# A change to a kernel

A Trainium2 kernel in Tile for eight cores. Each change is traced through the code before it is run; then its result is given, and at the end why.

## The inputs

From the reference program:

~~~python
kernel_name = 'mk_seq_postln_d1_jaxref_r4_c802eb'
_drawn_inputs = setup_float32
def setup_float32(seed: int=0):
    np.random.seed(seed)
    _w = jnp.asarray
    def _L0_attn_setup():
        import jax, jax.numpy as jnp
        import numpy as np
        import math
        D_MODEL = 512
        NUM_HEADS = 16
        HEAD_DIM = D_MODEL // NUM_HEADS
        key = jax.random.key(0)
        k_x, k_wqkv, k_bqkv, k_wo, k_bo = jax.random.split(key, 5)
        B, S = (2, 512)
        scale = 1.0 / math.sqrt(D_MODEL)
        return {'x': jax.random.normal(k_x, (B, S, D_MODEL), dtype=jnp.float32), 'w_qkv': jax.random.normal(k_wqkv, (3 * D_MODEL, D_MODEL), dtype=jnp.float32) * scale, 'b_qkv': jax.random.normal(k_bqkv, (3 * D_MODEL,), dtype=jnp.float32) * 0.01, 'w_out': jax.random.normal(k_wo, (D_MODEL, D_MODEL), dtype=jnp.float32) * scale, 'b_out': jax.random.normal(k_bo, (D_MODEL,), dtype=jnp.float32) * 0.01}
    _L0_attn_in = _L0_attn_setup()
    def _L0_ffn_setup():
        import jax, jax.numpy as jnp
        import numpy as np
        @jax.custom_vjp
        def ste_sign(x):
            return jnp.sign(x)
        def _ste_fwd(x):
            return (jnp.sign(x), None)
        def _ste_bwd(_, g):
            return (g,)
        ste_sign.defvjp(_ste_fwd, _ste_bwd)
        D_MODEL = 512
        D_HIDDEN = 2048
        key = jax.random.key(0)
        k_x, k_up, k_dn = jax.random.split(key, 3)
        x = jax.random.normal(k_x, (2, 512, D_MODEL), dtype=jnp.float32)
        up_weight = jax.random.normal(k_up, (D_HIDDEN, D_MODEL), dtype=jnp.float32) * 0.02
        down_weight = jax.random.normal(k_dn, (D_MODEL, D_HIDDEN), dtype=jnp.float32) * 0.02
        up_scale = jnp.ones((D_HIDDEN,), dtype=jnp.float32)
        down_scale = jnp.ones((D_MODEL,), dtype=jnp.float32)
        output_scale = jnp.ones((1,), dtype=jnp.float32)
        return {'x': x, 'up_weight': up_weight, 'down_weight': down_weight, 'up_scale': up_scale, 'down_scale': down_scale, 'output_scale': output_scale}
    _L0_ffn_in = _L0_ffn_setup()
    _d = {'L0_attn_x': _L0_attn_in['x'], 'L0_attn_w_qkv': _L0_attn_in['w_qkv'], 'L0_attn_b_qkv': _L0_attn_in['b_qkv'], 'L0_attn_w_out': _L0_attn_in['w_out'], 'L0_attn_b_out': _L0_attn_in['b_out'], 'L0_ffn_up_weight': _L0_ffn_in['up_weight'], 'L0_ffn_down_weight': _L0_ffn_in['down_weight'], 'L0_ffn_up_scale': _L0_ffn_in['up_scale'], 'L0_ffn_down_scale': _L0_ffn_in['down_scale'], 'L0_ffn_output_scale': _L0_ffn_in['output_scale']}
    _x0 = _d['L0_attn_x']
    _d['L0_attn_x'] = jax.random.normal(jax.random.fold_in(jax.random.key(0), 1), (2, 1024, 512), dtype=_x0.dtype)
    del _x0
    return _d
def setup_float32(seed=0):
    import zlib
    import numpy as np
    out = dict(_drawn_inputs(seed))
    spreads = {'L0_ffn_up_scale': (1.0, 0.2), 'L0_ffn_down_scale': (1.0, 0.2)}
    factors = {'L0_attn_b_qkv': 6.112, 'L0_attn_b_out': 6.961}
    for name, (base, spread) in spreads.items():
        noise = np.random.default_rng([zlib.crc32(name.encode()), seed]).standard_normal(out[name].shape)
        drawn = base * np.exp(spread * noise) if base else spread * noise
        out[name] = jnp.asarray(drawn.astype(out[name].dtype))
    for name, factor in factors.items():
        out[name] = (out[name] * factor).astype(out[name].dtype)
    return out
def setup_inputs():
    return {k: jnp.asarray(v).astype(jnp.bfloat16) for k, v in setup_float32(0).items()}
~~~

## The kernel

This version passes the check below.

~~~python
import math
import concourse.bass as bass
import concourse.tile as tile
from concourse import mybir
from concourse.libnrt import (
    PhysicalAddress,
    get_dma_mask_from_physical,
    logical_to_physical_core_id,
)
F32 = mybir.dt.float32
BF16 = mybir.dt.bfloat16
ACT = mybir.ActivationFunctionType
ALU = mybir.AluOpType
ENG = mybir.EngineType
T = 1024
HD = 32
EPS = 1e-5
DN0, WSZ = 2048, 4096
NORM2 = 60.0 * math.sqrt(HD)
def input_shard_spec():
    four = ("core_b", "hbm")
    return {
        "L0_attn_x": ("core_a", None, None),
        "L0_attn_w_out": (None, four),
        "L0_ffn_up_weight": (four, None),
        "L0_ffn_down_weight": (None, four),
        "L0_ffn_up_scale": (four,),
    }
def _phys(arm, rank):
    lg = arm.logical - arm.logical % 8 + rank
    return logical_to_physical_core_id(lg, arm.node_id_4, trn_type="TRN2")
def _transfers(arm, jobs):
    me = _phys(arm, arm.logical % 8)
    b = arm.logical % 8 // 4 * 4
    places = {_phys(arm, b + i) for i in range(4)}
    taken, out = 0, []
    for e, moves, per, sem in jobs:
        pd = me ^ e
        assert pd in places
        free = get_dma_mask_from_physical(me, pd) & ~taken
        mine = [i for i in range(16) if free >> i & 1][:per]
        assert len(mine) == per
        mask = sum(1 << i for i in mine)
        taken |= mask
        pa = PhysicalAddress.from_phys(pd)
        pieces = [
            ([src], [bass.Dst(dst, rid=pa.rid, pnc=pa.pnc, write_sem=sem)]) for src, dst in moves
        ]
        if len(pieces) == 1:
            (srcs, (dst,)) = pieces[0]
            out.append(bass.RemoteDMATransfer(dma_engine_mask=mask, src=srcs[0], dst=dst))
        else:
            out.append(bass.RemoteDMATransfer(dma_engine_mask=mask, pieces=pieces))
    return out
def _to_root(arm, src, dst, per, sem):
    me, pd = _phys(arm, arm.logical % 8), _phys(arm, 0)
    free = get_dma_mask_from_physical(me, pd)
    mask = sum(1 << i for i in [i for i in range(16) if free >> i & 1][:per])
    pa = PhysicalAddress.from_phys(pd)
    return [
        bass.RemoteDMATransfer(
            dma_engine_mask=mask, src=src,
            dst=bass.Dst(dst, rid=pa.rid, pnc=pa.pnc, write_sem=sem),
        )
    ]
def kernel(tc, ins, outs):
    nc = tc.nc
    x = ins["L0_attn_x"]
    wqkv = ins["L0_attn_w_qkv"]
    bqkv = ins["L0_attn_b_qkv"]
    wo = ins["L0_attn_w_out"]
    bo = ins["L0_attn_b_out"]
    up = ins["L0_ffn_up_weight"]
    dn = ins["L0_ffn_down_weight"]
    ups = ins["L0_ffn_up_scale"]
    dns = ins["L0_ffn_down_scale"]
    osc = ins["L0_ffn_output_scale"]
    out = outs[0]
    POOL = [ENG.Pool]
    scale = 1.0 / math.sqrt(HD)
    with (
        tc.sbuf_pool(name="const", bufs=1) as cp,
        tc.sbuf_pool(name="work", bufs=2) as wp,
        tc.psum_pool(name="pss", bufs=2) as pS,
        tc.psum_pool(name="pso", bufs=1) as pO,
        tc.psum_pool(name="pst", bufs=2) as pT,
        tc.manual_schedule(engines={ENG.PE, ENG.Activation, ENG.DVE, ENG.Pool, ENG.SP}),
    ):
        nc.scalar.preload_act_table_set("natural_log_exp_and_others")
        xn = cp.tile([128, 8, 512], BF16, name="xn")
        xv = x[0].rearrange("(t p) d -> p t d", p=128)
        wn = cp.tile([128, 3, 512], BF16, name="wn")
        upn = cp.tile([128, 4, 512], BF16, name="upn")
        dnn = cp.tile([128, 4, 512], BF16, name="dnn")
        won = cp.tile([128, 4, 128], BF16, name="won")
        bqk = cp.tile([128, 2], BF16, name="bqk")
        bv = cp.tile([128, 128], BF16, name="bv")
        bot = cp.tile([128, 512], BF16, name="bot")
        ost = cp.tile([128, 1], BF16, name="ost")
        xr = cp.tile([128, 2, 512], BF16, name="xr")
        usb = cp.tile([128, 512], BF16, name="usb")
        dsb = cp.tile([128, 512], BF16, name="dsb")
        pid = nc.sync.partition_id()
        g = pid % 4
        nc.scalar.dma_start(out=xn[:, 0:2, :], in_=xv[:, 0:2, :])
        nc.scalar.dma_start(out=xn[:, 2:4, :], in_=xv[:, 2:4, :])
        nc.sync.dma_start(
            out=wn[:], in_=wqkv[:].rearrange("(i e) d -> e i d", i=3)[bass.ds(g * 128, 128)]
        )
        with nc.allow_non_contiguous_dma(reason="small vectors"):
            nc.sync.dma_start(
                out=bqk[:], in_=bqkv[:].rearrange("(i p) -> p i", i=3)[bass.ds(g * 128, 128), 0:2]
            )
        nc.sync.dma_start(
            out=bv[:], in_=bqkv[bass.ds(g * 128 + 1024, 128)].unsqueeze(0).to_broadcast([128, 128])
        )
        nc.sync.dma_start(out=usb[:], in_=ups[:].unsqueeze(0).to_broadcast([128, 512]))
        nc.sync.dma_start(out=dsb[:], in_=dns[:].unsqueeze(0).to_broadcast([128, 512]))
        nc.sync.dma_start(out=xn[:, 4:8, :], in_=xv[:, 4:8, :])
        nc.sync.dma_start(
            out=xr[:], in_=x[0].rearrange("(c q) d -> q c d", c=2)[bass.ds(g * 128, 128)]
        )
        nc.sync.dma_start(out=bot[:], in_=bo[:].unsqueeze(0).to_broadcast([128, 512]))
        nc.sync.dma_start(out=ost[:], in_=osc[:].unsqueeze(0).to_broadcast([128, 1]))
        wrm = cp.tile([128, 512], BF16, name="wrm")
        nc.vector.memset(wrm[:], 0.0)
        ident = cp.tile([128, 128], BF16, name="ident")
        nc.vector.memset(ident[:], 1.0)
        nc.gpsimd.affine_select(
            out=ident[:], in_=ident[:], compare_op=ALU.is_equal, fill=0.0, base=0,
            pattern=[[-1, 128]], channel_multiplier=1,
        )
        cmask = cp.tile([128, 128], BF16, name="cmask")
        nc.vector.memset(cmask[:], 1.0)
        nc.gpsimd.affine_select(
            out=cmask[:], in_=cmask[:], compare_op=ALU.is_ge, fill=0.0, base=0,
            pattern=[[1, 128]], channel_multiplier=-1,
        )
        nc.gpsimd.dma_start(out=upn[:], in_=up[:].rearrange("(i p) d -> p i d", p=128))
        nc.gpsimd.dma_start(out=won[:], in_=wo[:].rearrange("(i p) d -> p i d", p=128))
        nc.gpsimd.dma_start(out=dnn[:], in_=dn[:].rearrange("(i p) h -> p i h", p=128))
        ones = cp.tile([128, 32], BF16, name="ones")
        nc.vector.memset(ones[:], 1.0)
        allones = cp.tile([128, 128], BF16, name="allones")
        nc.gpsimd.memset(allones[:], 1.0)
        nmask = cp.tile([128, 2, 128], BF16, name="nmask")
        nc.gpsimd.memset(nmask[:], 0.0)
        for i, sgn_ in enumerate((1, -1)):
            nc.gpsimd.affine_select(
                out=nmask[:, i, :], in_=nmask[:, i, :], compare_op=ALU.is_ge, fill=-1e30, base=0,
                pattern=[[-sgn_, 128]], channel_multiplier=sgn_,
            )
        fine = [cp.tile([128, 1], BF16, name=f"fine{c}") for c in range(2)]
        hsel = cp.tile([128, 2], F32, name="hsel")
        nc.vector.memset(hsel[:], 0.0)
        for j in range(4):
            nc.vector.memset(hsel[32 * j : 32 * j + 32, j % 2 : j % 2 + 1], 1.0)
        blk = cp.tile([128, 2, 32], BF16, name="blk")
        nc.gpsimd.memset(blk[:], 0.0)
        for i in range(2):
            for j in range(4):
                nc.gpsimd.memset(blk[32 * j : 32 * j + 32, i, 4 * i + j : 4 * i + j + 1], 1.0)
        sq = [cp.tile([128, 2, 512], BF16, name=f"sq{c}") for c in range(2)]
        unsafe = [cp.tile([1, 1], mybir.dt.int32, name=f"unsafe{c}") for c in range(2)]
        epst = cp.tile([128, 1], F32, name="epst")
        nc.vector.memset(epst[:], EPS)
        Wo = cp.tile([128, 512], BF16, name="Wo")
        Wor = cp.tile([128, 3, 512], BF16, name="Wor")
        Wm = cp.tile([128, WSZ], BF16, name="Wm")
        Wr = cp.tile([128, 3, WSZ], BF16, name="Wr")
        OTr = [cp.tile([128, 4, 128], BF16, name=f"OTr{c}") for c in range(2)]
        Fin = [[cp.tile([128, 4, 512], BF16, name=f"Fin{c}{b}") for b in range(2)] for c in range(2)]
        for c in range(2):
            for b in range(2):
                nc.vector.memset(Fin[c][b][:].bitcast(F32), 0.0)
        def W(s, lo, hi):
            return Wm[:, lo:hi] if s == 0 else Wr[:, s - 1, lo:hi]
        def WO(s):
            return Wo[:] if s == 0 else Wor[:, s - 1]
        pw = pS.tile([128, 2, 512], F32, name="pw", tag="S")
        for i in range(8):
            nc.tensor.matmul(pw[:, i % 2, :], lhsT=wrm[:, 0:128], rhs=wrm[:], start=True, stop=True)
        with tc.collective(
            replica_groups=[list(range(8))],
            shared_outs=[Wor[:], Wr[:], OTr[0][:], OTr[1][:], *[Fin[c][b][:] for c in range(2) for b in range(2)]],
            sems=12,
        ) as cc:
            s_a1, s_a2, s_a3, s_b1, s_b2, s_b3, *rest = cc.sems
            s_o, s_f = rest[0:2], [rest[2:4], rest[4:6]]
            xT = cp.tile([128, 4, T], BF16, name="xT")
            wT = cp.tile([128, 4, 384], BF16, name="wT")
            QT = cp.tile([128, T], BF16, name="QT")
            KT = [cp.tile([128, T], BF16, name=f"KT{i}") for i in range(2)]
            V = cp.tile([128, 8, 128], BF16, name="V")
            bqkf = cp.tile([128, 2], F32, name="bqkf")
            Kf = cp.tile([128, T], BF16, name="Kf")
            ostf = cp.tile([128, 1], F32, name="ostf")
            xrf = cp.tile([128, 2, 512], F32, name="xrf")
            def x_transpose(c, pool, tag, engines):
                for h in range(2):
                    p = pool.tile([128, 4, 256], BF16, name="pxt", tag=tag)
                    for t in range(2):
                        for k in range(4):
                            nc.tensor.transpose(
                                p[:, k, t * 128 : t * 128 + 128],
                                xn[:, c * 4 + h * 2 + t, k * 128 : k * 128 + 128],
                                ident[:],
                            )
                    lo = c * 512 + h * 256
                    engines[h](out=xT[:, :, lo : lo + 256], in_=p[:])
                    yield
            def run(gen):
                for _ in gen:
                    pass
            def w_transpose(i, eng):
                p = pT.tile([128, 4, 128], BF16, name="pwt", tag="t")
                for k in range(4):
                    nc.tensor.transpose(p[:, k, :], wn[:, i, k * 128 : k * 128 + 128], ident[:])
                eng(out=wT[:, :, i * 128 : i * 128 + 128], in_=p[:])
            def qk_proj(i, c):
                sl = slice(c * 512, c * 512 + 512)
                p = pT.tile([128, 512], F32, name="pqk", tag="t")
                for k in range(4):
                    nc.tensor.matmul(
                        p[:], lhsT=wT[:, k, i * 128 : i * 128 + 128], rhs=xT[:, k, sl],
                        start=k == 0, stop=k == 3,
                    )
                    if k == 1:
                        yield
                if i == 0:
                    nc.vector.tensor_scalar(
                        out=QT[:, sl], in0=p[:], scalar1=bqkf[:, 0:1], scalar2=None, op0=ALU.add
                    )
                else:
                    nc.vector.tensor_scalar(
                        out=Kf[:, sl], in0=p[:], scalar1=bqkf[:, 1:2], scalar2=None, op0=ALU.add
                    )
                    for h in range(2):
                        nc.vector.tensor_scalar(
                            out=KT[h][:, sl], in0=Kf[:, sl], scalar1=hsel[:, h : h + 1], scalar2=None,
                            op0=ALU.mult,
                        )
                yield
            def v_proj(c):
                p = pT.tile([128, 4, 128], F32, name="pv", tag="t")
                for t in range(4):
                    for k in range(4):
                        nc.tensor.matmul(
                            p[:, t, :], lhsT=xT[:, k, c * 512 + t * 128 : c * 512 + t * 128 + 128],
                            rhs=wT[:, k, 256:384], start=k == 0, stop=k == 3,
                        )
                    if t == 1:
                        yield
                nc.vector.tensor_tensor(
                    out=V[:, c * 4 : c * 4 + 4, :], in0=p[:],
                    in1=bv[:].unsqueeze(1).to_broadcast([128, 4, 128]), op=ALU.add,
                )
                yield
            vcopy, acopy = nc.vector.tensor_copy, nc.scalar.copy
            run(x_transpose(0, pS, "S", (vcopy, acopy)))
            w_transpose(0, vcopy)
            w_transpose(1, acopy)
            w_transpose(2, vcopy)
            nc.vector.tensor_copy(out=bqkf[:], in_=bqk[:])
            sgn = [cp.tile([128, 4, 512], BF16, name=f"sgn{i}") for i in range(2)]
            def sign(i):
                nc.scalar.activation(out=sgn[i][:], in_=(upn, dnn)[i][:], func=ACT.Sign)
            sign(0)
            run(qk_proj(0, 0))
            run(qk_proj(1, 0))
            run(v_proj(0))
            def wo_prep():
                p = pT.tile([128, 4, 128], BF16, name="pwo", tag="t")
                for i in range(4):
                    nc.tensor.transpose(p[:, i, :], won[:, i, :], ident[:])
                nc.vector.tensor_copy(out=Wo[:], in_=p[:].rearrange("p a b -> p (a b)"))
                yield
            def sign_prep(w):
                scl = (usb, dsb)[w]
                for k in range(4):
                    p = pT.tile([128, 4, 128], BF16, name="pup", tag="t")
                    for i in range(4):
                        nc.tensor.transpose(p[:, i, :], sgn[w][:, i, k * 128 : k * 128 + 128], ident[:])
                    nc.vector.tensor_tensor(
                        out=Wm[:, w * DN0 + k * 512 : w * DN0 + k * 512 + 512],
                        in0=p[:].rearrange("p a b -> p (a b)"), in1=scl[:], op=ALU.mult,
                    )
                    yield
            def w_direct(s1, s2, src, dst):
                for arm in tc.SwitchCoreId(POOL):
                    cc.remote_dma_fused(
                        _transfers(
                            arm,
                            [
                                (e, [(a, d[:, e - 1]) for a, d in zip(src, dst)], n, s.sem)
                                for e, s, n in ((2, s2, 10), (1, s1, 6))
                            ],
                        )
                    )
            def w_forward(s3, src):
                for arm in tc.SwitchCoreId(POOL):
                    cc.remote_dma_fused(
                        _transfers(arm, [(1, [(a[:, 1], a[:, 2]) for a in src], 16, s3.sem)])
                    )
            OTs = [cp.tile([128, 512], BF16, name=f"OTs{c}") for c in range(2)]
            steps = [(0, kb) for kb in range(4)] + [(1, kb) for kb in range(8)]
            def squares(i, c):
                src = (QT, Kf)[i][:, c * 512 : c * 512 + 512]
                nc.gpsimd.tensor_tensor(out=sq[c][:, i, :], in0=src, in1=src, op=ALU.mult)
            def bound(c):
                pn = pT.tile([128, 128], F32, name="pn", tag="t")
                for i in range(2):
                    for j in range(4):
                        nc.tensor.matmul(
                            pn[32 * j : 32 * j + 32, :], lhsT=blk[:, i, :],
                            rhs=sq[c][:, i, j * 128 : j * 128 + 128], start=i == 0, stop=i == 1,
                            tile_position=(0, 32 * j),
                        )
                mx = wp.tile([128, 1], F32, name="mx")
                nc.vector.reduce_max(out=mx[:], in_=pn[:], axis=mybir.AxisListType.X)
                nc.vector.tensor_scalar(
                    out=fine[c][:], in0=mx[:], scalar1=NORM2, scalar2=None, op0=ALU.is_le
                )
            def flag(c):
                pc = pT.tile([1, 1], F32, name="pc", tag="t")
                for i in range(c + 1):
                    nc.tensor.matmul(
                        pc[:], lhsT=fine[i][:], rhs=ones[:, 0:1], start=i == 0, stop=i == c
                    )
                nc.vector.tensor_scalar(
                    out=unsafe[c][:], in0=pc[:], scalar1=128.0 * (c + 1) - 0.5, scalar2=None,
                    op0=ALU.is_lt,
                )
                return nc.values_load(
                    unsafe[c][:], engines=[ENG.PE, ENG.Activation, ENG.DVE], min_val=0, max_val=1
                )
            def guarded(c, po, pz):
                nk = (c + 1) * 512
                mrow = wp.tile([128, 4, 4], F32, name="mrow")
                for t in range(4):
                    hi = c * 512 + t * 128 + 128
                    q = c * 512 + t * 128
                    for j in range(4):
                        pr, jj = j % 2, j // 2
                        s = pS.tile([128, 2, 512], F32, name="s", tag="S")
                        row = s[:].rearrange("p a b -> p (a b)")
                        for lo in range(0, hi, 512):
                            top = min(lo + 512, hi)
                            nc.tensor.matmul(
                                row[:, lo:top], lhsT=QT[64 * jj : 64 * jj + 64, q : q + 128],
                                rhs=KT[pr][64 * jj : 64 * jj + 64, lo:top],
                                start=True, stop=top < hi,
                            )
                        nc.tensor.matmul(
                            row[:, q:hi], lhsT=ident[:], rhs=nmask[:, 0, :], start=False, stop=True
                        )
                        nc.vector.reduce_max(
                            out=mrow[:, t, j : j + 1], in_=row[:, 0:hi], axis=mybir.AxisListType.X
                        )
                dg = wp.tile([128, 4, 512], BF16, name="dg", bufs=1)
                for t in range(4):
                    for j in range(4):
                        nc.vector.tensor_scalar(
                            out=dg[:, j, t * 128 : t * 128 + 128], in0=ident[:],
                            scalar1=mrow[:, t, j : j + 1], scalar2=-1.0, op0=ALU.mult, op1=ALU.mult,
                        )
                for kb in range(4 * c + 4):
                    off = max(0, kb - 4 * c) * 128
                    w = 512 - off
                    pt = wp.tile([128, 4, 512], BF16, name="pt", bufs=5)
                    for pr in range(2):
                        s = pS.tile([128, 2, 512], F32, name="s", tag="S")
                        for jj in range(2):
                            j = jj * 2 + pr
                            nc.tensor.matmul(
                                s[:, jj, :w],
                                lhsT=KT[pr][64 * jj : 64 * jj + 64, kb * 128 : kb * 128 + 128],
                                rhs=QT[64 * jj : 64 * jj + 64, c * 512 + off : c * 512 + 512],
                                start=True, stop=False,
                            )
                            nc.tensor.matmul(
                                s[:, jj, :w], lhsT=allones[:], rhs=dg[:, j, off:],
                                start=False, stop=kb < 4 * c,
                            )
                            if kb >= 4 * c:
                                nc.tensor.matmul(
                                    s[:, jj, :128], lhsT=ident[:], rhs=nmask[:, 1, :],
                                    start=False, stop=True,
                                )
                        nc.scalar.activation(
                            out=pt[:, pr * 2 : pr * 2 + 2, :w], in_=s[:, :, :w], func=ACT.Exp,
                            scale=scale,
                        )
                    pv(c, kb, pt, po, pz)
            def scores(c, kb, pt, pr):
                off = max(0, kb - 4 * c) * 128
                w = 512 - off
                s = pS.tile([128, 2, 512], F32, name="s", tag="S")
                for jj in range(2):
                    nc.tensor.matmul(
                        s[:, jj, :w], lhsT=KT[pr][64 * jj : 64 * jj + 64, kb * 128 : kb * 128 + 128],
                        rhs=QT[64 * jj : 64 * jj + 64, c * 512 + off : c * 512 + 512],
                        start=True, stop=True,
                    )
                nc.scalar.activation(
                    out=pt[:, pr * 2 : pr * 2 + 2, :w], in_=s[:, :, :w], func=ACT.Exp, scale=scale
                )
            def mask(c, kb, pt):
                if kb >= 4 * c:
                    nc.vector.tensor_tensor(
                        out=pt[:, :, :128], in0=pt[:, :, :128],
                        in1=cmask[:].unsqueeze(1).to_broadcast([128, 4, 128]), op=ALU.mult,
                    )
            def pv(c, kb, pt, po, pz):
                off = max(0, kb - 4 * c) * 128
                w = 512 - off
                last = kb == 4 * c + 3
                for dst, lhs in ((po, None), (pz, ones[:])):
                    for j in range(4):
                        nc.tensor.matmul(
                            dst[32 * j : 32 * j + 32, off:],
                            lhsT=V[:, kb, 32 * j : 32 * j + 32] if lhs is None else lhs,
                            rhs=pt[:, (j % 2) * 2 + j // 2, :w], start=kb == 0, stop=last,
                            tile_position=(0, 32 * j),
                        )
            def normalise(c, po, pz):
                lz = wp.tile([128, 512], F32, name="lz")
                rz = wp.tile([128, 512], F32, name="rz")
                nc.scalar.activation(out=lz[:], in_=pz[:], func=ACT.Ln)
                nc.scalar.activation(out=rz[:], in_=lz[:], func=ACT.Exp, scale=-1.0)
                def finish():
                    nc.vector.tensor_tensor(
                        out=OTs[c][:], in0=po[:], in1=rz[:], op=ALU.mult
                    )
                return finish
            def exchange(c):
                for arm in tc.SwitchCoreId(POOL):
                    b = arm.logical % 8 // 4 * 4
                    me = _phys(arm, arm.logical % 8)
                    rank = {_phys(arm, b + i): i for i in range(4)}
                    cc.remote_dma_fused(
                        _transfers(
                            arm,
                            [
                                (e, [(OTs[c][:, d * 128 : d * 128 + 128], OTr[c][:, e, :])], n, s_o[c].sem)
                                for e, n in ((2, 6), (3, 6), (1, 2), (0, 2))
                                for d in [rank[me ^ e]]
                            ],
                        )
                    )
                cc.wait_inc(s_o[c], 16, acquire=[OTr[c][:]])
            def attention():
                n = len(steps)
                pts, acc, unsafe_c = {}, {}, {}
                for i in range(2):
                    squares(i, 0)
                def pv_step(i):
                    c, kb = steps[i]
                    if kb == 0:
                        acc[c] = (
                            pO.tile([128, 512], F32, name="po", tag="o"),
                            pO.tile([128, 512], F32, name="pz", tag="z"),
                        )
                    pv(c, kb, pts.pop(i), *acc[c])
                pvs = {1: [0], 3: [1, 2], 4: [3], 6: [4, 5], 8: [6, 7], 10: [8, 9]}
                for i in range(n):
                    c, kb = steps[i]
                    pts[i] = wp.tile([128, 4, 512], BF16, name="pt", bufs=5)
                    scores(c, kb, pts[i], 0)
                    scores(c, kb, pts[i], 1)
                    if i == 2:
                        sign(1)
                    for k in pvs.get(i, ()):
                        pv_step(k)
                    if i == 1:
                        bound(0)
                    if i == 3:
                        unsafe_c[0] = flag(0)
                    if i == 4:
                        with tc.If(unsafe_c[0] == 1, preferred_fallthrough_block=False):
                            guarded(0, *acc[0])
                    fin = normalise(0, *acc[0]) if i == 4 else None
                    if i == 8:
                        bound(1)
                    if i == 10:
                        unsafe_c[1] = flag(1)
                    yield i
                    mask(c, kb, pts[i])
                    if fin:
                        fin()
                        exchange(0)
                        w_forward_a()
                pv_step(n - 2)
                pv_step(n - 1)
                with tc.If(unsafe_c[1] == 1, preferred_fallthrough_block=False):
                    guarded(1, *acc[1])
                normalise(1, *acc[1])()
                exchange(1)
            def rstd(mv):
                rs = wp.tile([128, 1], F32, name="rs")
                nc.scalar.activation(out=rs[:], in_=mv[:, 1:2], func=ACT.Ln, bias=epst[:])
                nc.scalar.activation(out=rs[:], in_=rs[:], func=ACT.Exp, scale=-0.5)
                return rs
            def norm(o, y, mv, rs):
                nc.vector.tensor_scalar(
                    out=o, in0=y, scalar1=mv[:, 0:1], scalar2=rs[:], op0=ALU.subtract, op1=ALU.mult
                )
            def tail(c):
                nh = 2 if c else 1
                wd = 512 // nh
                cols = [slice(i * wd, i * wd + wd) for i in range(nh)]
                st = wp.tile([128, nh, 6], F32, name=f"st{c}")
                mv = wp.tile([128, 2], F32, name=f"mv{c}")
                y = wp.tile([128, 512], F32, name=f"y{c}")
                for i, cl in enumerate(cols):
                    if c:
                        pp = pO.tile([128, wd], F32, name="pp", tag="oz"[i])
                    else:
                        pp = pT.tile([128, wd], F32, name="pp", tag="t")
                    for k in range(4):
                        nc.tensor.matmul(
                            pp[:], lhsT=OTr[c][:, k, :], rhs=WO(k)[:, cl], start=k == 0, stop=k == 3
                        )
                    nc.vector.tensor_tensor(out=y[:, cl], in0=pp[:], in1=xrf[:, c, cl], op=ALU.add)
                    nc.vector.bn_stats(out=st[:, i, :], in_=y[:, cl])
                nc.vector.bn_aggr(out=mv[:], in_=st[:])
                yield "pp"
                rs = rstd(mv)
                x1b = wp.tile([128, 512], BF16, name="x1b")
                norm(x1b[:], y[:], mv, rs)
                yield "ln"
                pt = pT.tile([128, 4, 128], BF16, name="px1", tag="t")
                for k in range(4):
                    nc.tensor.transpose(pt[:, k, :], x1b[:, k * 128 : k * 128 + 128], ident[:])
                x1T = wp.tile([128, 4, 128], BF16, name="x1T")
                nc.vector.tensor_copy(out=x1T[:], in_=pt[:])
                x1 = wp.tile([128, 512], F32, name="x1")
                norm(x1[:], y[:], mv, rs)
                yield "x1"
                hT = wp.tile([128, 16, 128], BF16, name="hT")
                for s in range(4):
                    if c == 0:
                        ph = pT.tile([128, 4, 128], F32, name="ph", tag="t")
                    elif s < 2:
                        ph = pS.tile([128, 2, 4, 128], F32, name="ph", tag="S")[:, 0]
                    else:
                        ph = pO.tile([128, 4, 128], F32, name="ph", tag="oz"[s % 2])
                    for i in range(4):
                        for k in range(4):
                            o = k * 512 + i * 128
                            nc.tensor.matmul(
                                ph[:, i, :], lhsT=W(s, o, o + 128), rhs=x1T[:, k, :],
                                start=k == 0, stop=k == 3,
                            )
                        if i == 3:
                            if s % 2 and c == 1:
                                nc.scalar.activation(
                                    out=hT[:, s * 4 : s * 4 + 4, :], in_=ph[:, :, :], func=ACT.Relu
                                )
                            else:
                                nc.vector.tensor_scalar_max(
                                    out=hT[:, s * 4 : s * 4 + 4, :], in0=ph[:, :, :], scalar1=0.0
                                )
                        if i % 2:
                            yield "up"
                z = wp.tile([128, 512], F32, name="z")
                st = wp.tile([128, nh, 6], F32, name=f"st{c}")
                mv = wp.tile([128, 2], F32, name=f"mv{c}")
                for i, cl in enumerate(cols):
                    pf = pT.tile([128, wd], F32, name="pf", tag="t")
                    for h in range(16):
                        o = DN0 + (h % 4) * 512
                        nc.tensor.matmul(
                            pf[:], lhsT=hT[:, h, :], rhs=W(h // 4, o + cl.start, o + cl.stop),
                            start=h == 0, stop=h == 15,
                        )
                        if h % 2:
                            yield "dn"
                    nc.vector.scalar_tensor_tensor(
                        out=z[:, cl], in0=pf[:], scalar=ostf[:], in1=x1[:, cl], op0=ALU.mult, op1=ALU.add
                    )
                    nc.vector.bn_stats(out=st[:, i, :], in_=z[:, cl])
                nc.vector.bn_aggr(out=mv[:], in_=st[:])
                yield "z"
                rs = rstd(mv)
                fo = wp.tile([128, 512], BF16, name="fo")
                norm(fo[:], z[:], mv, rs)
                for arm in tc.SwitchCoreId(POOL):
                    r = arm.logical % 8
                    b = r // 4
                    cc.remote_dma_fused(
                        _to_root(arm, fo[:], Fin[c][b][:, r % 4, :], 8, s_f[c][b].sem)
                    )
                    if r == 0:
                        for b in range(2):
                            cc.wait_inc(s_f[c][b], 32, acquire=[Fin[c][b][:]])
                ov = out.rearrange("b (c q p) d -> c p b q d", c=2, q=4, p=128)
                for b in range(2):
                    nc.sync.dma_start(out=ov[c, :, b], in_=Fin[c][b][:])
                yield "out"
            def fillers():
                yield from sign_prep(0)
                yield from wo_prep()
                w_direct(s_a1, s_a2, (Wo[:], Wm[:, 0:DN0]), (Wor, Wr[:, :, 0:DN0]))
                yield from x_transpose(1, pT, "t", (vcopy, vcopy))
                yield from qk_proj(0, 1)
                yield from sign_prep(1)
                yield from qk_proj(1, 1)
                yield from v_proj(1)
                nc.vector.tensor_copy(out=ostf[:], in_=ost[:])
                yield "end"
            def w_forward_a():
                cc.wait_inc(s_a2, 10, acquire=[Wor[:, 1], Wr[:, 1, 0:DN0]])
                w_forward(s_a3, (Wor, Wr[:, :, 0:DN0]))
                cc.wait_inc(s_a1, 6, acquire=[Wor[:, 0], Wr[:, 0, 0:DN0]])
                cc.wait_inc(s_a3, 16, acquire=[Wor[:, 2], Wr[:, 2, 0:DN0]])
            def w_b():
                w_direct(s_b1, s_b2, (Wm[:, DN0:],), (Wr[:, :, DN0:],))
                cc.wait_inc(s_b2, 10, acquire=[Wr[:, 1, DN0:]])
                w_forward(s_b3, (Wr[:, :, DN0:],))
                cc.wait_inc(s_b1, 6, acquire=[Wr[:, 0, DN0:]])
                cc.wait_inc(s_b3, 16, acquire=[Wr[:, 2, DN0:]])
            for c in range(2):
                nc.gpsimd.tensor_tensor(out=xrf[:, c, :], in0=xr[:, c, :], in1=bot[:], op=ALU.add)
            fill = fillers()
            def pop(gen, n=1):
                for _ in range(n):
                    next(gen, None)
            t0, t1 = tail(0), tail(1)
            plan = {0: 3, 1: 2, 2: 2, 3: 2, 4: 1, 5: 4, 6: 1, 7: 3}
            for i in attention():
                if i in plan:
                    pop(fill, plan[i])
                if i == 7:
                    for k in range(2):
                        squares(k, 1)
                    w_b()
                if i >= 8:
                    pop(t0, {8: 1, 9: 1, 10: 1, 11: 3}[i])
            pop(t0, 5)
            pop(t1)
            pop(t0, 4)
            pop(t1)
            pop(t0, 3)
            pop(t1)
            for _ in range(8):
                pop(t1)
            pop(t0)
            pop(t1, 4)
            pop(t0)
            for _ in t0:
                pass
            for _ in t1:
                pass
~~~

## The check

Each version is built for the chip and then run in the instruction-level simulator with its race detector on. The run must end, and the outputs must be finite and agree with the reference within bounds. A version can fail by a data race, a semaphore race, a deadlock, NaN or inf, wrong values, a read of memory that it has not written, or a refusal by the build. The simulator fills memory that was never written with NaN and refuses most reads of bytes that still belong to an earlier tile. Tile gives a tile its slot at its first write; tiles of one tag take their slots in the order in which the code first writes them, while other ready work may be reordered; a deadlock over slots is found when the kernel is built. The race detector takes semaphore waits and drains, with what follows from them, as order. Queue order serves between TensorE's matmuls and transposes, except in the row-tile case below; on another engine it does not order a compute instruction's write after an earlier compute instruction's read, whatever the distance. It also counts as data races, when nothing orders them, two engines on one PSUM bank and 32-partition quadrant, reads included; two matmuls from different row tiles of one tiling mode into one bank and quadrant; and two Pool instructions in which different Q7 cores both read or both write the same 16 partitions, the cores being counted from each operand's start partition. A wait on an engine's compute instruction covers its earlier compute instructions. Most reads of SBUF or PSUM bytes last written under another tensor's name are refused, padding included.

## Change 1, to the kernel above

~~~diff
--- before.py
+++ after.py
@@ -16,7 +16,7 @@
 HD = 32
 EPS = 1e-5
 DN0, WSZ = 2048, 4096
-NORM2 = 60.0 * math.sqrt(HD)
+ZMAX = math.exp(40.0)
 def input_shard_spec():
     four = ("core_b", "hbm")
     return {
@@ -131,7 +131,7 @@
             pattern=[[-1, 128]], channel_multiplier=1,
         )
         cmask = cp.tile([128, 128], BF16, name="cmask")
-        nc.vector.memset(cmask[:], 1.0)
+        nc.vector.memset(cmask[:], 3e38)
         nc.gpsimd.affine_select(
             out=cmask[:], in_=cmask[:], compare_op=ALU.is_ge, fill=0.0, base=0,
             pattern=[[1, 128]], channel_multiplier=-1,
@@ -155,12 +155,6 @@
         nc.vector.memset(hsel[:], 0.0)
         for j in range(4):
             nc.vector.memset(hsel[32 * j : 32 * j + 32, j % 2 : j % 2 + 1], 1.0)
-        blk = cp.tile([128, 2, 32], BF16, name="blk")
-        nc.gpsimd.memset(blk[:], 0.0)
-        for i in range(2):
-            for j in range(4):
-                nc.gpsimd.memset(blk[32 * j : 32 * j + 32, i, 4 * i + j : 4 * i + j + 1], 1.0)
-        sq = [cp.tile([128, 2, 512], BF16, name=f"sq{c}") for c in range(2)]
         unsafe = [cp.tile([1, 1], mybir.dt.int32, name=f"unsafe{c}") for c in range(2)]
         epst = cp.tile([128, 1], F32, name="epst")
         nc.vector.memset(epst[:], EPS)
@@ -304,38 +298,30 @@
                     )
             OTs = [cp.tile([128, 512], BF16, name=f"OTs{c}") for c in range(2)]
             steps = [(0, kb) for kb in range(4)] + [(1, kb) for kb in range(8)]
-            def squares(i, c):
-                src = (QT, Kf)[i][:, c * 512 : c * 512 + 512]
-                nc.gpsimd.tensor_tensor(out=sq[c][:, i, :], in0=src, in1=src, op=ALU.mult)
-            def bound(c):
-                pn = pT.tile([128, 128], F32, name="pn", tag="t")
-                for i in range(2):
-                    for j in range(4):
-                        nc.tensor.matmul(
-                            pn[32 * j : 32 * j + 32, :], lhsT=blk[:, i, :],
-                            rhs=sq[c][:, i, j * 128 : j * 128 + 128], start=i == 0, stop=i == 1,
-                            tile_position=(0, 32 * j),
-                        )
-                mx = wp.tile([128, 1], F32, name="mx")
-                nc.vector.reduce_max(out=mx[:], in_=pn[:], axis=mybir.AxisListType.X)
+            def check(c, pz, rz):
+                both = wp.tile([128, 512], F32, name="both")
+                tot = wp.tile([128, 1], F32, name="tot")
+                nc.vector.scalar_tensor_tensor(
+                    out=both[:], in0=pz[:], scalar=1.0, in1=rz[:], op0=ALU.mult, op1=ALU.add,
+                    accum_out=tot[:],
+                )
                 nc.vector.tensor_scalar(
-                    out=fine[c][:], in0=mx[:], scalar1=NORM2, scalar2=None, op0=ALU.is_le
+                    out=fine[c][:], in0=tot[:], scalar1=ZMAX, scalar2=None, op0=ALU.is_le
                 )
             def flag(c):
                 pc = pT.tile([1, 1], F32, name="pc", tag="t")
-                for i in range(c + 1):
-                    nc.tensor.matmul(
-                        pc[:], lhsT=fine[i][:], rhs=ones[:, 0:1], start=i == 0, stop=i == c
-                    )
+                nc.tensor.matmul(pc[:], lhsT=fine[c][:], rhs=ones[:, 0:1], start=True, stop=True)
                 nc.vector.tensor_scalar(
-                    out=unsafe[c][:], in0=pc[:], scalar1=128.0 * (c + 1) - 0.5, scalar2=None,
-                    op0=ALU.is_lt,
+                    out=unsafe[c][:], in0=pc[:], scalar1=127.5, scalar2=None, op0=ALU.is_lt
                 )
+            def load_flag(c):
                 return nc.values_load(
-                    unsafe[c][:], engines=[ENG.PE, ENG.Activation, ENG.DVE], min_val=0, max_val=1
+                    unsafe[c][:], engines=[ENG.PE, ENG.Activation, ENG.DVE],
+                    skip_runtime_bounds_check_because="a comparison's result, only branched on",
                 )
-            def guarded(c, po, pz):
-                nk = (c + 1) * 512
+            def guarded(c):
+                po = pO.tile([128, 512], F32, name="po", tag="o")
+                pz = pO.tile([128, 512], F32, name="pz", tag="z")
                 mrow = wp.tile([128, 4, 4], F32, name="mrow")
                 for t in range(4):
                     hi = c * 512 + t * 128 + 128
@@ -392,6 +378,8 @@
                             scale=scale,
                         )
                     pv(c, kb, pt, po, pz)
+                rz = inverse(pz)
+                scaled(c, po, rz)
             def scores(c, kb, pt, pr):
                 off = max(0, kb - 4 * c) * 128
                 w = 512 - off
@@ -409,7 +397,7 @@
                 if kb >= 4 * c:
                     nc.vector.tensor_tensor(
                         out=pt[:, :, :128], in0=pt[:, :, :128],
-                        in1=cmask[:].unsqueeze(1).to_broadcast([128, 4, 128]), op=ALU.mult,
+                        in1=cmask[:].unsqueeze(1).to_broadcast([128, 4, 128]), op=ALU.min,
                     )
             def pv(c, kb, pt, po, pz):
                 off = max(0, kb - 4 * c) * 128
@@ -423,16 +411,14 @@
                             rhs=pt[:, (j % 2) * 2 + j // 2, :w], start=kb == 0, stop=last,
                             tile_position=(0, 32 * j),
                         )
-            def normalise(c, po, pz):
+            def inverse(pz):
                 lz = wp.tile([128, 512], F32, name="lz")
                 rz = wp.tile([128, 512], F32, name="rz")
                 nc.scalar.activation(out=lz[:], in_=pz[:], func=ACT.Ln)
                 nc.scalar.activation(out=rz[:], in_=lz[:], func=ACT.Exp, scale=-1.0)
-                def finish():
-                    nc.vector.tensor_tensor(
-                        out=OTs[c][:], in0=po[:], in1=rz[:], op=ALU.mult
-                    )
-                return finish
+                return rz
+            def scaled(c, po, rz):
+                nc.vector.tensor_tensor(out=OTs[c][:], in0=po[:], in1=rz[:], op=ALU.mult)
             def exchange(c):
                 for arm in tc.SwitchCoreId(POOL):
                     b = arm.logical % 8 // 4 * 4
@@ -451,9 +437,7 @@
                 cc.wait_inc(s_o[c], 16, acquire=[OTr[c][:]])
             def attention():
                 n = len(steps)
-                pts, acc, unsafe_c = {}, {}, {}
-                for i in range(2):
-                    squares(i, 0)
+                pts, acc = {}, {}
                 def pv_step(i):
                     c, kb = steps[i]
                     if kb == 0:
@@ -468,33 +452,32 @@
                     pts[i] = wp.tile([128, 4, 512], BF16, name="pt", bufs=5)
                     scores(c, kb, pts[i], 0)
                     scores(c, kb, pts[i], 1)
-                    if i == 2:
+                    if i == 3:
                         sign(1)
+                    if i == 5:
+                        flag(0)
+                    if i == 6:
+                        with tc.If(load_flag(0) == 1, preferred_fallthrough_block=False):
+                            guarded(0)
                     for k in pvs.get(i, ()):
                         pv_step(k)
-                    if i == 1:
-                        bound(0)
-                    if i == 3:
-                        unsafe_c[0] = flag(0)
-                    if i == 4:
-                        with tc.If(unsafe_c[0] == 1, preferred_fallthrough_block=False):
-                            guarded(0, *acc[0])
-                    fin = normalise(0, *acc[0]) if i == 4 else None
-                    if i == 8:
-                        bound(1)
-                    if i == 10:
-                        unsafe_c[1] = flag(1)
+                    rz = inverse(acc[0][1]) if i == 4 else None
                     yield i
                     mask(c, kb, pts[i])
-                    if fin:
-                        fin()
+                    if rz:
+                        scaled(0, acc[0][0], rz)
+                        check(0, acc[0][1], rz)
+                    if i == 6:
                         exchange(0)
                         w_forward_a()
                 pv_step(n - 2)
                 pv_step(n - 1)
-                with tc.If(unsafe_c[1] == 1, preferred_fallthrough_block=False):
-                    guarded(1, *acc[1])
-                normalise(1, *acc[1])()
+                rz = inverse(acc[1][1])
+                scaled(1, acc[1][0], rz)
+                check(1, acc[1][1], rz)
+                flag(1)
+                with tc.If(load_flag(1) == 1, preferred_fallthrough_block=False):
+                    guarded(1)
                 exchange(1)
             def rstd(mv):
                 rs = wp.tile([128, 1], F32, name="rs")
@@ -632,8 +615,6 @@
                 if i in plan:
                     pop(fill, plan[i])
                 if i == 7:
-                    for k in range(2):
-                        squares(k, 1)
                     w_b()
                 if i >= 8:
                     pop(t0, {8: 1, 9: 1, 10: 1, 11: 3}[i])
~~~

### Trace

1. The hunks, in order.
   - `NORM2` becomes `ZMAX = math.exp(40.0)`.
   - `cmask` memset changes from 1.0 to 3e38.
   - `blk` and `sq` are removed.
   - `squares` and `bound` give way to `check(c, pz, rz)` with new tiles `both` and `tot`. `flag` shrinks to one matmul, and `load_flag` is split out.
   - `guarded(c)` takes its own `po` and `pz` (pool pO, tags "o" and "z", bufs=1) and ends with `inverse` and `scaled`.
   - `mask` uses `ALU.min`.
   - `normalise` is split into `inverse` and `scaled`.
   - In `attention`, `sign(1)` moves from i=2 to i=3, `flag(0)` to i=5, the `If` to i=6, and `exchange(0)` with `w_forward_a` to the end of i=6. For c=1, check, flag and `If` follow `scaled`.
   - The `squares` calls at i=7 go.

2. Names. `NORM2`, `blk` and `sq` were read only in the removed `bound` and `squares`. `fine[c]` is still made in the setup. `Kf` keeps its reader, the KT products. No dangling name is found.

3. Mask. 3e38 lies below the largest bf16 (about 3.39e38), so memset stays finite, and `affine_select` puts 0.0 at the masked places. Exp outputs are at least 0, so min(p, 3e38)=p and min(p, 0)=0. For i=0..3 and i=8..11 the first 128 columns are masked as before. Equal values result.

4. Is `check` legal for its engine? `in0=pz[:]` is the one PSUM tensor input and `rz` is SBUF fp32. The Trainium skill's PSUM page allows a VectorE instruction at most one PSUM tensor input, so the second-input-reads-zeros case is not met. Outputs `both` and `tot` are fp32 in SBUF, `tot` at [128,1]. Which op folds `accum_out` is not printed; with op1 add, the natural fold is a sum.

5. Values. Inputs are normal and the projection weights carry 1/sqrt(512), so q and k entries are of order 1 and scaled scores of order 1. z is at most a few thousand. 1/z is largest in row 0, where z=exp(s00), giving tens at most. The sum of z+1/z over 512 columns is around 1e6, far under exp(40)=2.4e17. Thus `fine` is 1 on all 128 partitions, the matmul gives 128, and 128<127.5 is false: `unsafe`=0. A max fold would give the same flag. The branch is not taken.

6. Ownership of tags "o" and "z". `acc[0]` is first written in pv_step(0) at i=1 and completed by pv_step(3) at i=4. Its last readers are `scaled` and `check` after that yield. `guarded(0)` first writes its own pair at i=6, and the `If` stands before `for k in pvs.get(i, ())`, so `acc[1]` (pv_step(4), i=6) follows it. Order: acc[0], guarded(0), acc[1], guarded(1), then tail(1)'s `pp`. Each predecessor's last reader is traced before the successor's first write, so bufs=1 forms no cycle.

7. Can the `pt` slots deadlock inside `guarded(0)`? At i=6 before the pv loop, steps 0..3 are popped, and pts[4], pts[5], pts[6] are live: 3 of 5. `guarded(0)` writes four `pt` tiles. A strict ring would place its third on pts[4]'s slot, whose release is pv_step(4), after the If. But slots come from a free pool. Two slots are free, and `pv(c, kb, pt, po, pz)` ends each tile before the third is written. Free-pool allocation closes it. For `guarded(1)`, pv_step(11) has run and all five are free.

8. Tag "t", two banks. By the plan 3,2,2,2,1,4,1,3, the fill count is 10 at the start of i=5: inside `sign_prep(1)`, with its tile consumed. `pc` finds room. At the start of i=6 the count is 14: `qk_proj(1,1)` stands at its k==1 yield, so `pqk` is half accumulated across the If. Could the branch disturb it? `guarded` uses pS and pO only, so its start flags hit other banks; has_written clears are per bank and quadrant. The group resumes intact.

9. For `flag(1)`, t0 has had 1+1+1+3=6 pops: pp, ln, x1, up, up, up. `ph` of s=1 is open in one bank; `ph` of s=0 was read by its `tensor_scalar_max` in an earlier pop. `pc` takes that bank, then s=2 needs a bank only after pops that finish s=1 or free `pc`. No wait runs backwards.

10. Moved reads. `sign(1)` at i=3 writes `sgn[1]`; the first `sign_prep(1)` trip is fill pop 10, at i=4, later in code. `w_direct` for a happens at pop 6 (i=2), before `w_forward_a`. `w_b` at i=7 follows pop 13 (i=5), the last write of `Wm[:, DN0:]`. `OTr[0]` is acquired at i=6, ahead of `pop(t0)` at i=8.

11. Exchange. Does `OTs[0]` reach the DMA before a guarded rewrite? `exchange(0)` is traced after the `If`, so Pool's dependency is on both DVE writes. `exchange(1)` likewise follows its `If`. Semaphore counts are unchanged: 6+6+2+2=16 for `s_o`, and 10, 6 and 16 for the weight forwards. All eight cores run the same Pool order. Removing `squares` drops only waits that served `sq`.

12. PSUM sharing. `pz` is read by ACT (`Ln`) and DVE (`check`). `check` reads `rz`, which follows `lz`, so the DVE read comes after the ACT read through data. `po` is read by DVE only, after PE finishes; `acc[1]`'s overwrite waits on the release.

13. Space. `both` adds 2×2048 = 4096 bytes; `sq` removes 2×2048 = 4096, and `blk` 128 more. `tot` replaces `mx`. No growth.

14. `values_load` now passes `skip_runtime_bounds_check_because` without min and max. Its signature is not printed, and neither is that of `accum_out`; no verdict can rest on either.

15. Weighing: no fault follows from the printed lines. The riskiest new access is `guarded(0)` taking "o" and "z" between `acc[0]` and `acc[1]`. It is closed by the `If` standing above the pv loop, with `check(0, acc[0][1], rz)` two steps earlier. What remains open is the builder's view of the two new keywords and of four `pt` tiles with three live. The forecast is a pass.

Verdict before the run: it passes the check (chance of passing: 82 in 100).

### Result

The version deadlocked.

~~~text
concourse.bass_interp.DeadlockException: Deadlock detected!
Tile pt_1086 (needed by I-1001, BassTileConditionalBlock from kernel.py::460) is waiting for a slot of tag 'pt' (without tag= or offset=, a tile's tag is its name) of pool 'work' (bufs=5); only 3 of that tag's slots are held (by pt_922, pt_954, pt_987), but this control-flow block can't start until as many are free as its body uses.
If the tiles on a line above must be live at the same time, raise bufs= for their tag or give some of them another tag.
Core 0, ins I-1193, InstMatmult from kernel.py::408 deadlocked waiting for instruction I-1001, BassTileConditionalBlock from kernel.py::460 to start in instruction I-1193
Core 0, ins I-1193, InstMatmult from kernel.py::408 deadlocked waiting for instruction I-1103, InstMatmult from kernel.py::408 to start in instruction I-1193
Core 0, ins I-1194, InstMatmult from kernel.py::408 deadlocked waiting for instruction I-1193, InstMatmult from kernel.py::408 to start in instruction I-1194
Core 0, ins I-1196, InstMatmult from kernel.py::408 deadlocked waiting for instruction I-1195, InstMatmult from /op
~~~

## Trying a fix

The message says the block from kernel.py::460 cannot start: its body needs more `pt` slots than the two left of `bufs=5`, three being held. Those are likely `pts[4]`, `pts[5]` and `pts[6]`: at i=6 the `If` stands before `pv_step(4)` and `pv_step(5)`, which alone free two of them and follow the block on TensorE. `guarded(0)` makes four `pt` tiles, and the block wants their slots before it starts, so step 7's reuse inside the body comes too late. Moving the `If` from i=4, where one tile was live, to i=6 set this off. The printed message is cut. The repair must fit the body into two slots. Moving the `pv` steps up would put `acc[1]` before `guarded(0)` on tags "o" and "z"; one reused `pt` tile costs no space and serves `guarded(1)` too.

~~~diff
--- before.py
+++ after.py
@@ -351,8 +351,8 @@
                             scalar1=mrow[:, t, j : j + 1], scalar2=-1.0, op0=ALU.mult, op1=ALU.mult,
                         )
+                pt = wp.tile([128, 4, 512], BF16, name="pt", bufs=5)
                 for kb in range(4 * c + 4):
                     off = max(0, kb - 4 * c) * 128
                     w = 512 - off
-                    pt = wp.tile([128, 4, 512], BF16, name="pt", bufs=5)
                     for pr in range(2):
                         s = pS.tile([128, 2, 512], F32, name="s", tag="S")
~~~

The body now takes one `pt` slot while two are free at i=6, and all five are free at `guarded(1)`. Each later `Exp` into the tile waits for the `pv` matmuls that read it, and those precede it in the code, so no cycle arises. Space is unchanged. The other tags of the body look free: "S" after the exps, "o" and "z" after `check`. A fault hidden behind the deadlock, in `accum_out` or the later exchange, remains the main risk. Chance of passing: 85 in 100.

The patched version passed the check.

The run confirms that one `pt` tile for the guarded body removes the deadlock, and it shows no second fault. By step 5's arithmetic the branch is not taken, so the run says little of the body's values, and the patched version was not run on a chip. The patch cures the fault for the check. The same line serves `guarded(1)`; no other place needs mending. Fitting the body into two slots was not the only possible repair: the message also names a larger `bufs=` and another tag.

## Why change 1 failed

The rule that decides the case is the message's own: this control-flow block can't start until as many of tag `pt`'s slots are free as its body uses. In the kernel before change 1 the `If` stood at i == 4, after `pv_step(3)`. One step's tile was live there, so four of the five slots were free for the body's four tiles. At i == 6 the three held tiles have their last readers, the `pv` matmuls, after the block, so the block waits for slots that only later work can free.

On a chip. The build stops while the instructions are being ordered, so no program exists and nothing reaches a chip.

The trace in hindsight. Step 7 counted correctly, three live of five and four tiles in the body, then closed the question wrongly. It said that slots "come from a free pool" and that "`pv(c, kb, pt, po, pz)` ends each tile before the third is written". That assumes that slots are claimed and returned one at a time inside the `If`. Nothing tested this against the block being scheduled as one unit, which must have its slots free before it starts.

The printed code held a hint: the earlier placement left exactly 5 − 1 = 4 slots for four tiles, and the new one leaves 5 − 3 = 2. Setting those counts side by side would have shown the danger.

Step 15 listed the four `pt` tiles with three live as open, yet named the "o" and "z" tags as the riskiest access. Step 7's clearance of `guarded(1)` holds: its body makes eight tiles for five slots, but all five are free there, and the kernel before the change passed with the same count.

To carry over. When a conditional block is moved, count the slots of each shared tag still held at its new place by tiles whose last reader comes later, and require the slots that its body's own new tiles use to be free before it starts, not one by one inside it.
